# A change to a kernel

A Trainium2 kernel in raw Bass. Each change is traced through the code before it is run; then its result is given, and at the end why.

## The inputs

From the reference program:

~~~python
kernel_name = 'mk_xattn_seq_d1_seqx_r4_2646a0'
~~~

The reference program's inputs, by name, type and shape:

~~~text
x: float32 [2, 1024, 256]
ctx_1024: float32 [2, 77, 256]
L0_xattn_sa_wq: float32 [256, 256]
L0_xattn_sa_bq: float32 [256]
L0_xattn_sa_wk: float32 [256, 256]
L0_xattn_sa_bk: float32 [256]
L0_xattn_sa_wv: float32 [256, 256]
L0_xattn_sa_bv: float32 [256]
L0_xattn_sa_wo: float32 [256, 256]
L0_xattn_sa_bo: float32 [256]
L0_xattn_ca_wq: float32 [256, 256]
L0_xattn_ca_bq: float32 [256]
L0_xattn_ca_wk: float32 [256, 256]
L0_xattn_ca_bk: float32 [256]
L0_xattn_ca_wv: float32 [256, 256]
L0_xattn_ca_bv: float32 [256]
L0_xattn_ca_wo: float32 [256, 256]
L0_xattn_ca_bo: float32 [256]
L0_xattn_ln1_g: float32 [256]
L0_xattn_ln1_b: float32 [256]
L0_xattn_ln2_g: float32 [256]
L0_xattn_ln2_b: float32 [256]
L0_xattn_ln3_g: float32 [256]
L0_xattn_ln3_b: float32 [256]
L0_xattn_router_w: float32 [256, 8]
L0_xattn_router_b: float32 [8]
L0_xattn_e_w1: float32 [8, 256, 1024]
L0_xattn_e_b1: float32 [8, 1024]
L0_xattn_e_w2: float32 [8, 1024, 256]
L0_xattn_e_b2: float32 [8, 256]
~~~

## The kernel

This version passes the check below. Parts that the changes do not touch are left out, as marked.

~~~python
from contextlib import ExitStack
import concourse.bass as bass
from concourse import mybir
P = 128
B, S, D = 2, 1024, 256
SE = 77
H, HD = 16, 16
E, FF = 8, 1024
EPS = 1e-5
KC = D // P
FC = FF // P
T = B * S
NT = T // P
TB = S // P
HH = P // HD
QUAD = 4
QG = 512
NG = S // QG
BANK = 512
VW = 2 * HD
Q_PART = (0, 0, 1, 1, 0, 2)
K_PART = (0, 1, 0, 1, 2, 0)
NGR = len(Q_PART)
R_S = NGR * HD
R_M = R_S + 3
NEG = -1e30
NSLOT = (2 * T + E * (P - 1)) // P
NPARAM = 10
MORE = 11776
class Mark:
    def __init__(self, sem, value):
        self.sem, self.value = sem, value
class Engine:
    def __init__(self, sem):
        self.sem, self.count, self.queue, self.waited = sem, 0, [], {}
    def wait(self, *marks):
        for m in marks:
            if m is not None and self.waited.get(id(m.sem), 0) < m.value:
                self.waited[id(m.sem)] = m.value
                self.queue.append((lambda e, m=m: e.wait_ge(m.sem, m.value), None, 0))
    def do(self, call, *after):
        self.wait(*after)
        self.queue.append((call, None, 0))
    def mark(self, call, *after):
        self.wait(*after)
        self.count += 1
        self.queue.append((call, self.sem, 1))
        return Mark(self.sem, self.count)
    def dma(self, call, stream, *after):
        self.wait(*after)
        stream.count += 16
        self.queue.append((call, stream.sem, 16))
        return Mark(stream.sem, stream.count)
    def run(self, e):
        for call, sem, inc in self.queue:
            made = call(e)
            if sem is not None:
                made.then_inc(sem, inc)
class Stream:
    def __init__(self, sem):
        self.sem, self.count = sem, 0
class Ring:
    def __init__(self, buffers):
        self.buffers, self.free, self.at = buffers, [()] * len(buffers), -1
    def next(self):
        self.at = (self.at + 1) % len(self.buffers)
        free, self.free[self.at] = self.free[self.at], None
        assert free is not None, "a buffer is taken again before it was given back"
# ... lines 69 to 79 stand in the diff
        step()
def build(nc, x, ctx_in, par, wts, router_w, w1, b1, w2, b2, out):
    f32, bf16, i32, u32 = mybir.dt.float32, mybir.dt.bfloat16, mybir.dt.int32, mybir.dt.uint32
    ALU, ACT, AX = mybir.AluOpType, mybir.ActivationFunctionType, mybir.AxisListType
    stack = ExitStack()
    with stack:
        def sb(name, shape, dt=f32):
            return stack.enter_context(nc.sbuf_tensor(name, shape, dt))
        n_sem = [0]
        def stream(name):
            n_sem[0] += 1
            return Stream(stack.enter_context(nc.semaphore(f"dma_{name}_{n_sem[0]}")))
        PE, ACTE, DVE, POOL, SP = (Engine(stack.enter_context(nc.semaphore(f"done_{n}")))
                                   for n in ("pe", "act", "dve", "pool", "sp"))
        parts_d = nc.dram_tensor("parts_scratch", [2 * B * (H // HH), 2, 3, P, S], bf16, kind="Internal").ap()
        negm_d = nc.dram_tensor("negmax_scratch", [2 * B * (H // HH), 3, HH, S], bf16, kind="Internal").ap()
# ... lines 96 to 98 left out
        param = sb("param_rows", [P, NPARAM, D])
        ident = sb("ident", [P, P])
        identb = sb("identb", [P, P], bf16)
        mask_qk = sb("mask_qk", [P, P], bf16)
        b_qk = sb("b_qk", [P, 2, 2, KC])
# ... lines 104 to 107 left out
        mv = sb("mean_var", [P, NT, 2])
        rstd = sb("rstd", [P, NT])
        sdev = sb("sdev", [P, NT])
        pm = sb("part_max", [P, TB, HH, 2])
        negm = sb("neg_max", [P, TB, HH])
        negp = sb("neg_max_parts", [P, TB, 3, HH], bf16)
        negr = sb("neg_max_rest", [P, TB, HH])
        rsum = sb("recip_sum", [P, 2, QUAD, QUAD])
        (A_BV, A_BO, C_BV, C_BO, G1, B1N, G2, B2N, G3, B3N) = range(NPARAM)
        W_WORDS = 2 * E * KC * FF
        arena = sb("arena", [P, W_WORDS])
        more = sb("arena_more", [P, MORE])
        at = {"arena": 0, "more": 0}
        def cut(where, words):
            a = at[where]
            at[where] += words
            whole = arena if where == "arena" else more
            assert at[where] <= whole.shape[1], (where, at[where])
            return whole[:, a:a + words]
        def cut_bf(where, n):
            return cut(where, n // 2).bitcast(bf16)
        w1_sb = arena[:, 0:W_WORDS // 2]
        w2_sb = arena[:, W_WORDS // 2:W_WORDS]
        EW = KC * FF
        ka = [cut_bf("arena", HH * S).rearrange("p (h t) -> p h t", h=HH) for _ in range(2)]
# ... lines 133 to 149 stand in the diff
        at["more"] = 0
        slot_x = [cut("more", D) for _ in range(3)]
        slot_xT = [cut("more", D).rearrange("p (c n) -> p c n", c=KC) for _ in range(2)]
        bias12 = [cut("more", FF + D) for _ in range(3)]
        hid = [cut("more", FF) for _ in range(2)]
# ... lines 155 to 161 stand in the diff
        banks = Ring(work)
        pairs = Ring(st2)
        o_free = [()]
        s_x = [stream("x") for _ in range(B)]
        x_in = [SP.dma(lambda e, b=b: e.dma_start(res[:, b * TB:(b + 1) * TB, :],
                                                  x[b].rearrange("(t p) n -> p t n", p=P)), s_x[b])
                for b in range(B)]
        s_w = stream("w_self")
        for i in range(4):
            w_in = ACTE.dma(lambda e, i=i: e.dma_start(w_self[i], wts[i].rearrange("(c p) n -> p c n", p=P)), s_w)
        s_bc = stream("bias_cols")
        for a in range(2):
            for i in range(2):
                bc_in = SP.dma(lambda e, a=a, i=i: e.dma_start(
# ... lines 176 to 178 left out
        for i, row in enumerate(par["rows"]):
            par_in = SP.dma(lambda e, i=i, row=row: e.dma_start(
                param[:, i, :], row.rearrange("(o n) -> o n", o=1).to_broadcast([P, D])), s_pr)
        par_in = SP.dma(lambda e: e.dma_start(
            rbias[:, :], par["rb"].rearrange("(o n) -> o n", o=1).to_broadcast([P, E])), s_pr)
        s_wc = stream("w_cross")
        for i in range(4):
            wc_in = ACTE.dma(lambda e, i=i: e.dma_start(w_cross[i], wts[4 + i].rearrange("(c p) n -> p c n", p=P)), s_wc)
        wc_in = ACTE.dma(lambda e: e.dma_start(rw[:, :, :], router_w.rearrange("(c p) n -> p c n", p=P)), s_wc)
        wc_in = ACTE.dma(lambda e: e.dma_start(ctxn[0:SE, :, :], ctx_in.rearrange("b s n -> s b n")), s_wc)
# ... lines 189 to 196 left out
        idb_ok = DVE.mark(lambda e: e.tensor_copy(identb[:, :], ident[:, :]), id_ok)
# ... lines 198 to 209 left out
        x_t_free = [()]
        def transpose_tile(t, ready, dst, free, evac):
            i, bank, bfree = banks.next()
            PE.wait(ready, id_ok, *bfree)
# ... lines 214 to 216 left out
            src = bank[:, 0:D].rearrange("p (c n) -> p c n", c=KC)
            if evac is ACTE:
                done = ACTE.mark(lambda e: e.copy(dst, src), m, *free)
            else:
                done = DVE.mark(lambda e: e.tensor_copy(dst, src), m, *free)
            banks.release(i, done)
            return done
        def x_t_steps(b, ready, say):
            def step(t):
                say[t] = transpose_tile(b * TB + t, ready[t], xT[:, :, t * P:(t + 1) * P],
                                        x_t_free[0], ACTE if t % 2 else DVE)
# ... lines 228 to 234 stand in the diff
                self.n, self.cross, self.b, self.hh, self.slot = n, cross, b, hh, n % 2
# ... lines 236 to 242 stand in the diff
                if n0 == 0:
                    box["f"] = f_ring.next()
                fi, f, ffree = box["f"]
                w = min(BANK, n_tok - n0)
                i, bank, bfree = banks.next()
                PE.wait(w_ok, *bfree)
                for m in src_ok(n0, w):
                    PE.wait(m)
                for c in range(KC):
                    m = (PE.mark if c == KC - 1 else PE.do)(lambda e, c=c: e.matmul(
                        bank[:, 0:w], weights[:, c, st.hh * P:(st.hh + 1) * P], src(c, n0, w),
# ... lines 254 to 271 stand in the diff
                for k in range(3):
# ... lines 273 to 278 stand in the diff
                for g in range(NGR):
# ... lines 280 to 290 stand in the diff
                i, bank, bfree = banks.next()
                nk = 1 if st.cross else 4
                rows = SE if st.cross else P
                PE.wait(w_ok, *bfree)
                for k in range(nk):
                    for mk in src_ok((k0 + k) * P, rows):
                        PE.wait(mk)
                    for c in range(KC):
                        m = (PE.mark if k == nk - 1 and c == KC - 1 else PE.do)(lambda e, k=k, c=c: e.matmul(
                            bank[0:rows, k * P:(k + 1) * P], src(c, (k0 + k) * P, rows),
                            weights[:, c, st.hh * P:(st.hh + 1) * P], start=(c == 0), stop=(c == KC - 1)))
                if not st.cross:
                    x_t_free[0] = x_t_free[0] + (m,)
                bias = param[0:rows, row, st.hh * P:(st.hh + 1) * P].rearrange("p (h d) -> p h d", h=HH)
                key = "vac" if st.cross else "va"
                DVE.wait(m, par_in, *slot_free[key][st.slot])
                for k in range(nk):
                    to = vac[st.slot][0:rows, :, 0:HD] if st.cross else va[st.slot][:, k0 + k, :, 0:HD]
                    frm = bank[0:rows, k * P:(k + 1) * P].rearrange("p (h d) -> p h d", h=HH)
                    d = DVE.mark(lambda e, to=to, frm=frm: e.tensor_tensor(to, frm, bias, ALU.add))
                banks.release(i, d)
                st.va_ok = (d, const_ok)
            return [lambda k0=k0: make(k0) for k0 in range(0, 1 if st.cross else TB, 4)]
        def max_steps(st):
            box = {}
            def item(qb, c, w, h0, nh, diagonal):
                i, bank, bfree = banks.next()
                PE.wait(*st.q_ok, *st.k_ok, *bfree, mask_ok, idb_ok)
                for j in range(nh):
                    h = h0 + j
                    m = (PE.mark if j == nh - 1 and not diagonal else PE.do)(lambda e, h=h, j=j: e.matmul(
                        bank[:, j * w:(j + 1) * w], st.qa[0:R_S, h, qb * P:(qb + 1) * P],
                        st.ka[0:R_S, h, c * BANK:c * BANK + w], start=True, stop=not diagonal))
                    if diagonal:
                        m = (PE.mark if j == nh - 1 else PE.do)(lambda e, j=j: e.matmul(
                            bank[:, (j + 1) * w - P:(j + 1) * w], identb[:, :], mask_qk[:, :],
# ... lines 327 to 367 stand in the diff
                    continue
                keys = (qb + 1) * P
                for c in range((keys + BANK - 1) // BANK):
                    w = min(BANK, keys - c * BANK)
                    nh = BANK // w
# ... lines 373 to 382 stand in the diff
            nkb = lambda g: 1 if st.cross else (g + 1) * (QG // P)
            def score(g, quad, kb, pair):
                rows = SE if st.cross else P
# ... lines 386 to 392 stand in the diff
                    k0 = 0 if st.cross else kb * P
                    m = (PE.mark if j == 1 and not diagonal else PE.do)(lambda e, h=h, j=j, k0=k0: e.matmul(
                        ps[0:rows, j, 0:w], st.ka[0:R_M, h, k0:k0 + rows],
                        st.qa[0:R_M, h, g * QG + skip:(g + 1) * QG], start=True, stop=not diagonal))
                    if diagonal:
                        m = (PE.mark if j == 1 else PE.do)(lambda e, j=j: e.matmul(
                            ps[:, j, 0:P], mask_qk[:, :], identb[:, :], start=False, stop=True))
                pi, prob, pfree = pt_ring.next()
# ... lines 401 to 406 stand in the diff
                PE.wait(*st.va_ok, *(o_free[0] if first else ()))
                for pair in range(2):
                    pi, prob, x_ok, rows, skip, w = pending.pop(0)
                    PE.wait(x_ok)
                    for j in range(2):
                        c = pair * 2 + j
                        h = quad * QUAD + c
                        v = vac[st.slot][0:rows, h, :] if st.cross else va[st.slot][:, kb, h, :]
# ... lines 415 to 418 left out
            def normalise(g, quad):
                oi, o, ofree = ot_ring.next()
                if (g + quad) % 2:
                    cp = ACTE.mark(lambda e: e.copy(o, o_ps[:, :]), box["pv"], *ofree)
                else:
                    cp = DVE.mark(lambda e: e.tensor_copy(o, o_ps[:, :]), box["pv"], *ofree)
                o_free[0] = (cp,)
                box[g, quad] = (oi, o, cp)
            def divide(g, quad):
                oi, o, cp = box[g, quad]
                i, bank, bfree = banks.next()
                PE.wait(cp, *bfree)
# ... lines 431 to 438 left out
                DVE.wait(r, *onat_free[st.b])
# ... lines 440 to 464 left out
        def norm_stats(t, src, ready, k):
            m = DVE.mark(lambda e: e.bn_stats(stat[:, k, :], src), ready, *stat_free[k])
            m = DVE.mark(lambda e: e.bn_aggr(mv[:, t, :], stat[:, k, :]), m)
            stat_free[k] = (m,)
            return m
        def norm_scale(t0, n, ready):
            m = ACTE.mark(lambda e: e.activation(sdev[:, t0:t0 + n], mv[:, t0:t0 + n, 1], ACT.Sqrt,
                                                 bias=epsc[:, 0:1]), ready, const_ok)
            return DVE.mark(lambda e: e.reciprocal(rstd[:, t0:t0 + n], sdev[:, t0:t0 + n]), m)
# ... lines 474 to 483 stand in the diff
                tt = b * TB + t
                m_b = POOL.mark(lambda e: e.tensor_tensor(res[:, tt, :], res[:, tt, :], param[:, bo, :], ALU.add),
                                par_in, *x_t_src_free[b])
                i, bank, bfree = banks.next()
                PE.wait(onat_ok[b], *bfree)
                for c in range(KC):
                    m = (PE.mark if c == KC - 1 else PE.do)(lambda e, c=c: e.transpose(
                        bank[:, c * P:(c + 1) * P], onat[b][:, t, c * P:(c + 1) * P], ident[:, :]))
                onat_free[b] = (m,)
                oi, o, ofree = onT_ring.next()
                cp = ACTE.mark(lambda e: e.copy(o, bank[:, 0:D].rearrange("p (c n) -> p c n", c=KC)), m, *ofree)
                banks.release(i, cp)
                i, bank2, bfree = banks.next()
                PE.wait(cp, w_ok, *bfree)
# ... lines 498 to 501 left out
                s = DVE.mark(lambda e: e.tensor_tensor(res[:, tt, :], bank2[:, 0:D], res[:, tt, :], ALU.add), m, m_b)
                banks.release(i, s)
                box["s"] = norm_stats(tt, res[:, tt, :], s, t % 2)
            def scale():
                box["r"] = norm_scale(b * TB, TB, box["s"])
            def apply(t):
                say[t] = norm_apply(b * TB + t, box["r"], g, bn)
            return ([lambda t=t: tile(t) for t in range(TB)] + [scale]
# ... lines 510 to 531 stand in the diff
                i, bank, bfree = banks.next()
                PE.wait(wc_in, id_ok, *bfree)
                for c in range(KC):
                    m = (PE.mark if c == KC - 1 else PE.do)(lambda e, c=c: e.transpose(
                        bank[:, c * P:c * P + SE], ctxn[0:SE, b, c * P:(c + 1) * P], ident[0:SE, 0:SE]))
                d = DVE.mark(lambda e: e.tensor_copy(
                    ctxT[:, b, :, :], bank[:, 0:KC * P].rearrange("p (c n) -> p c n", c=KC)[:, :, 0:SE]), m)
                banks.release(i, d)
# ... lines 540 to 588 stand in the diff
        tbanks = Ring([b for b in work if b is not logit_ps])
        tbanks.free = [banks.free[work.index(b)] for b in tbanks.buffers]
        for t in range(NT):
            i, bank, bfree = tbanks.next()
            PE.wait(norm2[t // TB][t % TB], *bfree)
            for c in range(KC):
                m = (PE.mark if c == KC - 1 else PE.do)(lambda e, c=c, bank=bank, t=t: e.transpose(
                    bank[:, c * P:(c + 1) * P], res[:, t, c * P:(c + 1) * P], ident[:, :]))
            xi, xt, xfree = x2_ring.next()
            cp = ACTE.mark(lambda e, xt=xt, bank=bank: e.copy(xt, bank[:, 0:D].rearrange("p (c n) -> p c n", c=KC)),
                           m, *xfree)
            tbanks.release(i, cp)
            PE.wait(cp, wc_in, *lfree)
            for c in range(KC):
                m = (PE.mark if c == KC - 1 else PE.do)(lambda e, c=c, xt=xt, t=t: e.matmul(
                    logit_ps[:, t * E:(t + 1) * E], xt[:, c, :], rw[:, c, :], start=(c == 0), stop=(c == KC - 1)))
# ... lines 605 to 615 stand in the diff
            spare[0] -= n
            a = spare[1]
            spare[1] += n
            assert spare[0] >= 0
            return more[:, a:a + n].bitcast(dt)
        lg = table(NE).rearrange("p (t e) -> p t e", t=NT)
        top = table(NE).rearrange("p (t e) -> p t e", t=NT)
        topi = table(NE, u32).rearrange("p (t e) -> p t e", t=NT)
# ... lines 624 to 641 left out
        pos = sb("slot", [P, 2, NT], i32)
# ... lines 643 to 678 left out
        wgt_ok = DVE.mark(lambda e: e.tensor_tensor(wgt[:, 1, :], wgt[:, 1, :], wgt[:, 0, :], ALU.mult), m)
# ... lines 680 to 690 left out
        PE.wait(m, tri_ok, *rfree)
# ... lines 692 to 698 left out
        rank_read = m
# ... lines 700 to 703 left out
        for ex in range(1, E):
# ... lines 705 to 715 left out
        pos_ok = DVE.mark(lambda e: e.tensor_copy(pos[:, :, :], posf[:, :, :]), m)
# ... lines 717 to 721 left out
        ej_ok = DVE.mark(lambda e: e.tensor_copy(ej[:, :], ejf[:, :]), m)
# ... lines 723 to 729 left out
        mbanks.free = [(rank_read, logits_ok, lg_ok)] * 3 + [pairs.free[0] + pairs.free[1]] * 2 + [o_free[0]]
        y_free_bank = st2[0]
        hid_ring, act_ring, hidT_ring = Ring(hid), Ring(act), Ring(hidT)
        sx_ring, sxT_ring, b12_ring, sy_ring = Ring(slot_x), Ring(slot_xT), Ring(bias12), Ring(slot_y)
        ybanks = Ring([st2[0][:, 0, :], st2[0][:, 1, :]])
        ybanks.free = [pairs.free[0] + pairs.free[1]] * 2
# ... lines 736 to 739 left out
        tiles = [dict() for _ in range(NSLOT)]
        def load(j):
            t = tiles[j]
            t["xi"], t["x"], free = sx_ring.next()
            t["x_in"] = SP.dma(lambda e: e.dma_start(t["x"], xs_d[j * P:(j + 1) * P, :]), s_sx[t["xi"]],
                               scattered, *more_free, *free)
            t["bi"], t["b"], free = b12_ring.next()
            SP.wait(ej_ok, *free)
            def biases(e, which):
                if which == 0:
                    t["ex"] = e.value_load(ej[0:1, j:j + 1], min_val=0, max_val=E - 1)
                    return e.dma_start(t["b"][:, 0:FF], b1[bass.ds(t["ex"], 1), :].to_broadcast([P, FF]))
                return e.dma_start(t["b"][:, FF:FF + D], b2[bass.ds(t["ex"], 1), :].to_broadcast([P, D]))
            SP.dma(lambda e: biases(e, 0), s_b12[t["bi"]])
            t["b_in"] = SP.dma(lambda e: biases(e, 1), s_b12[t["bi"]])
        def turn(j):
            t = tiles[j]
            i, bank, bfree = mbanks.next()
            PE.wait(t["x_in"], *bfree)
            for c in range(KC):
                m = (PE.mark if c == KC - 1 else PE.do)(lambda e, c=c: e.transpose(
                    bank[:, c * P:(c + 1) * P], t["x"][:, c * P:(c + 1) * P], ident[:, :]))
            sx_ring.release(t["xi"], m)
            t["xTi"], t["xT"], free = sxT_ring.next()
            t["xT_ok"] = ACTE.mark(lambda e: e.copy(
                t["xT"], bank[:, 0:D].rearrange("p (c n) -> p c n", c=KC)), m, *free)
# ... lines 766 to 772 stand in the diff
            for n in range(FF // BANK):
                i, bank, bfree = mbanks.next()
                PE.wait(*bfree)
                for c in range(KC):
                    def mm(e, n=n, c=c, bank=bank):
                        if n == 0 and c == 0:
                            first(e)
                        return e.matmul(bank, t["xT"][:, c, :],
                                        w1_sb[:, bass.ds(t["ex_pe"] * EW + (c * FF + n * BANK), BANK)],
                                        start=(c == 0), stop=(c == KC - 1))
                    m = (PE.mark if c == KC - 1 else PE.do)(mm)
                d = DVE.mark(lambda e, n=n, bank=bank: e.tensor_tensor(
                    hd[:, n * BANK:(n + 1) * BANK], bank, t["b"][:, n * BANK:(n + 1) * BANK], ALU.add),
                    m, t["b_in"], *hfree)
                mbanks.release(i, d)
            sxT_ring.release(t["xTi"], m)
            ai, t["act"], afree = act_ring.next()
# ... lines 790 to 798 stand in the diff
                PE.wait(*bfree)
                for q in range(4):
                    c = half * 4 + q
                    m = (PE.mark if q == 3 else PE.do)(lambda e, q=q, c=c, bank=bank: e.transpose(
                        bank[:, q * P:(q + 1) * P], t["act"][:, c * P:(c + 1) * P], ident[:, :]))
                src = bank.rearrange("p (c n) -> p c n", c=4)
                dst = hT[:, half * 4:half * 4 + 4, :]
                if half == 0:
                    a = ACTE.mark(lambda e, src=src, dst=dst: e.copy(dst, src), m, *tfree)
                else:
                    a = DVE.mark(lambda e, src=src, dst=dst: e.tensor_copy(dst, src), m, *tfree)
# ... lines 810 to 815 stand in the diff
                PE.wait(t["h", c // 4])
# ... lines 817 to 823 stand in the diff
            b12_ring.release(t["bi"], d)
            t["stored"] = ACTE.dma(lambda e: e.dma_start(ys_d[j * P:(j + 1) * P, :], y), s_sy[yi], d)
            sy_ring.release(yi, t["stored"])
        DVE.wait(*more_free)
        ACTE.wait(*more_free)
        load(0)
        turn(0)
        load(1)
# ... lines 832 to 846 stand in the diff
            gi, gt, gfree = g_ring.next()
            for k in range(2):
                got = POOL.dma(lambda e, t=t, k=k, gt=gt: e.indirect_dma_start(
                    gt[:, k, :], None, ys_d, bass.IndirectOffsetOnAxis(ap=pos[:, k, t:t + 1], axis=0)),
                    s_g[gi], *stored, *gfree)
            DVE.wait(got, wgt_ok, scattered)
            m = DVE.mark(lambda e, t=t, gt=gt: e.scalar_tensor_tensor(
# ... lines 854 to 858 left out
        scaled = norm_scale(0, NT, m)
        for t in range(NT):
            m = norm_apply(t, scaled, G3, B3N)
            done = SP.dma(lambda e, t=t: e.dma_start(
                out[t // TB, (t % TB) * P:(t % TB + 1) * P, :], res[:, t, :]), s_out, m)
        SP.wait(done)
        block = stack.enter_context(nc.Block())
        @block.tensor
        def _(e):
            PE.run(e)
        @block.scalar
        def _(e):
            ACTE.run(e)
        @block.vector
        def _(e):
            DVE.run(e)
        @block.gpsimd
        def _(e):
            POOL.run(e)
        @block.sync
        def _(e):
# ... lines 880 to 902 left out
~~~

## The check

Each version is built for the chip and then run in the instruction-level simulator with its race detector on. The run must end, and the outputs must be finite and agree with the reference within bounds. A version can fail by a data race, a semaphore race, a deadlock, NaN or inf, wrong values, a read of memory that it has not written, or a refusal by the build. The simulator fills memory that was never written with NaN and refuses most reads of bytes that still belong to an earlier tile.

## Change 1, to the kernel above

~~~diff
--- before.py
+++ after.py
@@ -69,11 +69,11 @@
         return self.at, self.buffers[self.at], free
     def release(self, i, *marks):
         self.free[i] = marks
-def interleave(main, side):
+def interleave(main, side, end=0.9):
     done = 0
     for i, step in enumerate(main):
         step()
-        while done < len(side) * (i + 1) // len(main):
+        while done < min(len(side), len(side) * (i + 1) // (end * len(main))):
             side[done]()
             done += 1
     for step in side[done:]:
@@ -133,17 +133,17 @@
         va = [cut("arena", TB * HH * VW).rearrange("p (k h v) -> p k h v", k=TB, h=HH) for _ in range(2)]
         w_self = [cut("arena", KC * D).rearrange("p (c n) -> p c n", c=KC) for _ in range(4)]
         qa = [cut_bf("arena", HH * S).rearrange("p (h t) -> p h t", h=HH) for _ in range(2)]
-        w_cross = [cut("arena", KC * D).rearrange("p (c n) -> p c n", c=KC) for _ in range(4)]
+        pt = [cut("arena", 2 * QG).rearrange("p (j q) -> p j q", j=2) for _ in range(4)]
+        f_sb = [cut("arena", S)]
         kac = [cut_bf("arena", HH * 80).rearrange("p (h t) -> p h t", h=HH) for _ in range(2)]
         vac = [cut("arena", HH * VW).rearrange("p (h v) -> p h v", h=HH) for _ in range(2)]
         ctxT = cut("arena", B * KC * SE).rearrange("p (b c n) -> p b c n", b=B, c=KC)
+        w_cross = [cut("arena", KC * D).rearrange("p (c n) -> p c n", c=KC) for _ in range(4)]
         ot = [cut("arena", QG) for _ in range(2)]
         ctxn = ot[0].rearrange("p (b n) -> p b n", b=B)
         onT = [cut("arena", D).rearrange("p (c n) -> p c n", c=KC) for _ in range(2)]
         xT = cut("more", KC * T // 2).rearrange("p (c n) -> p c n", c=KC)
-        pt = [cut("arena", 2 * QG).rearrange("p (j q) -> p j q", j=2) for _ in range(4)]
         onat = [cut("more", TB * D).rearrange("p (t n) -> p t n", t=TB) for _ in range(2)]
-        f_sb = [cut("arena", S)]
         part_sb = [[cut_bf("more", S) for _ in range(3)] for _ in range(2)]
         mT = cut_bf("more", S)
         y_sb = [cut("more", D) for _ in range(2)]
@@ -155,7 +155,9 @@
         act = [cut("more", FF) for _ in range(2)]
         hidT = [cut("more", FF).rearrange("p (c n) -> p c n", c=FC) for _ in range(1)]
         slot_y = [cut("more", D) for _ in range(2)]
-        gath = [cut("more", 2 * D).rearrange("p (k n) -> p k n", k=2) for _ in range(2)]
+        gath_more = [more[:, a:a + 2 * D] for a in range(0, at["more"] - 2 * D + 1, 2 * D)]
+        gath = [cut("more", 2 * D) for _ in range(2)]
+        gath_ring = [g.rearrange("p (k n) -> p k n", k=2) for g in gath + gath_more]
         st2 = [stack.enter_context(nc.psum_tensor(f"score_pair{i}", [P, 2, BANK], f32)) for i in range(2)]
         o_ps = stack.enter_context(nc.psum_tensor("out_acc", [P, BANK], f32))
         work = [stack.enter_context(nc.psum_tensor(f"work{i}", [P, BANK], f32))[:, :] for i in range(3)]
@@ -228,7 +230,7 @@
             return [lambda t=t: step(t) for t in range(TB)]
         f_ring, part_ring = Ring(f_sb), Ring(part_sb)
         slot_free = {"qa": [(), ()], "ka": [(), ()], "va": [(), ()], "kac": [(), ()], "vac": [(), ()]}
-        mT_free, pm_free, negp_free = [()], [()], [()]
+        mT_free, pm_free, negp_free = [(), ()], [(), ()], [(), ()]
         s_part = {}
         class Stage:
             def __init__(self, n, cross, b, hh):
@@ -236,7 +238,9 @@
                 self.keys = SE if cross else S
                 self.ka = (kac if cross else ka)[self.slot]
                 self.qa = qa[self.slot]
-                self.va_ok = self.q_ok = self.k_ok = self.m_ok = ()
+                self.loads = []
+                self.va_ok = self.q_ok = self.k_ok = ()
+                self.m_ok = [(), ()]
         def project_steps(st, which, src, n_tok, src_ok, weights, w_ok):
             box = {}
             def make(n0):
@@ -254,18 +258,21 @@
                         start=(c == 0), stop=(c == KC - 1)))
                 if which == 0:
                     x_t_free[0] = x_t_free[0] + (m,)
+                if n0 == 0:
+                    box["p"] = part_ring.next()
+                part, pfree = box["p"][1:]
+                bias = b_qk[:, int(st.cross), which, st.hh:st.hh + 1]
+                ACTE.do(lambda e: e.activation(part[0][:, n0:n0 + w], bank[:, 0:w], ACT.Identity, bias=bias),
+                        m, bc_in, *pfree)
                 box["made"] = ACTE.mark(lambda e: e.activation(
-                    f[:, n0:n0 + w], bank[:, 0:w], ACT.Identity,
-                    bias=b_qk[:, int(st.cross), which, st.hh:st.hh + 1]), m, bc_in, *ffree)
+                    f[:, n0:n0 + w], bank[:, 0:w], ACT.Identity, bias=bias), *ffree)
                 banks.release(i, box["made"])
             def split():
                 fi, f, _ = box["f"]
-                pi, part, pfree = part_ring.next()
+                pi, part, pfree = box["p"]
                 a, p = f[:, 0:n_tok], [q[:, 0:n_tok] for q in part]
-                POOL.wait(box["made"], *pfree)
-                m = POOL.mark(lambda e: e.tensor_copy(p[0], a))
-                m = POOL.mark(lambda e: e.tensor_tensor(a, a, p[0], ALU.subtract), m)
-                m = POOL.mark(lambda e: e.tensor_copy(p[1], a), m)
+                m = POOL.mark(lambda e: e.tensor_tensor(a, a, p[0], ALU.subtract), box["made"])
+                m = ACTE.mark(lambda e: e.copy(p[1], a), m)
                 m = POOL.mark(lambda e: e.tensor_tensor(p[2], a, p[1], ALU.subtract), m)
                 f_ring.release(fi, m)
                 out_s = s_part.setdefault(("out", pi), stream("parts_out"))
@@ -273,6 +280,8 @@
                     stored = SP.dma(lambda e, k=k: e.dma_start(parts_d[st.n, which, k, :, 0:n_tok], p[k]),
                                     out_s, m)
                 part_ring.release(pi, stored)
+                box["stored"] = stored
+            def load():
                 into = (st.qa, st.ka)[which]
                 key = "qa" if which == 0 else ("kac" if st.cross else "ka")
                 in_s = s_part.setdefault((key, st.slot), stream(f"{key}_in"))
@@ -280,11 +289,12 @@
                     loaded = SP.dma(lambda e, g=g: e.dma_start(
                         into[g * HD:(g + 1) * HD, :, 0:n_tok],
                         parts_d[st.n, which, (Q_PART, K_PART)[which][g], :, 0:n_tok]
-                        .rearrange("(h d) t -> d h t", d=HD)), in_s, stored, *slot_free[key][st.slot])
+                        .rearrange("(h d) t -> d h t", d=HD)), in_s, box["stored"], *slot_free[key][st.slot])
                 if which == 0:
                     st.q_ok = (loaded,)
                 else:
                     st.k_ok = (loaded, const_ok)
+            st.loads.append(load)
             return [lambda n0=n0: make(n0) for n0 in range(0, n_tok, BANK)] + [split]
         def v_steps(st, src, src_ok, weights, w_ok, row):
             def make(k0):
@@ -327,41 +337,49 @@
                             start=False, stop=True))
                 src = bank[:, 0:nh * w].rearrange("p (j k) -> p j k", j=nh)
                 r = DVE.mark(lambda e: e.tensor_reduce(pm[:, qb, h0:h0 + nh, c], src, AX.X, ALU.max),
-                             m, *pm_free[0])
+                             m, *pm_free[qb * P // QG])
                 banks.release(i, r)
                 box["r"] = r
-            def gather():
-                flat = negm[:, :, :].rearrange("p t h -> p (t h)")
+            def gather(g):
+                tl = slice(g * TB // NG, (g + 1) * TB // NG)
                 if st.cross:
                     m = DVE.mark(lambda e: e.tensor_scalar(
-                        negm[:, :, :], pm[:, :, :, 0], -1.0, None, ALU.mult), box["r"])
+                        negm[:, tl, :], pm[:, tl, :, 0], -1.0, None, ALU.mult), box["r"])
                 else:
                     m = DVE.mark(lambda e: e.tensor_reduce(
-                        negm[:, :, :], pm[:, :, :, :], AX.X, ALU.max, negate=True), box["r"])
-                pm_free[0] = (m,)
-                p = [negp[:, :, k, :] for k in range(3)]
-                m = DVE.mark(lambda e: e.tensor_copy(p[0], negm[:, :, :]), m, *negp_free[0])
-                m = DVE.mark(lambda e: e.tensor_tensor(negr[:, :, :], negm[:, :, :], p[0], ALU.subtract), m)
-                m = DVE.mark(lambda e: e.tensor_copy(p[1], negr[:, :, :]), m)
-                m = DVE.mark(lambda e: e.tensor_tensor(p[2], negr[:, :, :], p[1], ALU.subtract), m)
+                        negm[:, tl, :], pm[:, tl, :, :], AX.X, ALU.max, negate=True), box["r"])
+                pm_free[g] = (m,)
+                p = [negp[:, tl, k, :] for k in range(3)]
+                m = DVE.mark(lambda e: e.tensor_copy(p[0], negm[:, tl, :]), m, *negp_free[g])
+                m = DVE.mark(lambda e: e.tensor_tensor(negr[:, tl, :], negm[:, tl, :], p[0], ALU.subtract), m)
+                m = DVE.mark(lambda e: e.tensor_copy(p[1], negr[:, tl, :]), m)
+                m = DVE.mark(lambda e: e.tensor_tensor(p[2], negr[:, tl, :], p[1], ALU.subtract), m)
+                box["neg"] = m
+            def lay(g):
                 i, bank, bfree = banks.next()
-                rows = bank[0:3 * HH, :].bitcast(bf16)
-                PE.wait(m, idb_ok, *bfree)
-                for t in range(TB):
-                    t_m = (PE.mark if t == TB - 1 else PE.do)(lambda e, t=t: e.transpose(
-                        rows[:, t * P:(t + 1) * P], negp[:, t, :, :].rearrange("p k h -> p (k h)"), identb[:, :]))
-                negp_free[0] = (t_m,)
-                m = ACTE.mark(lambda e: e.copy(mT[0:3 * HH, :], rows), t_m, *mT_free[0])
+                rows = bank[0:3 * HH, 0:QG // 2].bitcast(bf16)
+                PE.wait(box["neg"], idb_ok, *bfree)
+                for t in range(QG // P):
+                    m = (PE.mark if t == QG // P - 1 else PE.do)(lambda e, t=t: e.transpose(
+                        rows[:, t * P:(t + 1) * P],
+                        negp[:, g * (QG // P) + t, :, :].rearrange("p k h -> p (k h)"), identb[:, :]))
+                negp_free[g] = (m,)
+                cols = slice(g * QG, (g + 1) * QG)
+                m = ACTE.mark(lambda e: e.copy(mT[0:3 * HH, cols], rows), m, *mT_free[g])
                 banks.release(i, m)
-                s = s_part.setdefault(("negm", 0), stream("negm_out"))
+                s = s_part.setdefault(("negm", g), stream("negm_out"))
                 stored = SP.dma(lambda e: e.dma_start(
-                    negm_d[st.n].rearrange("k h t -> (k h) t"), mT[0:3 * HH, :]), s, m)
-                mT_free[0] = (stored,)
-                s2 = s_part.setdefault(("negm_in", st.slot), stream("negm_in"))
-                st.m_ok = (SP.dma(lambda e: e.dma_start(st.qa[R_S:R_M, :, :], negm_d[st.n]), s2, stored,
-                                  *slot_free["qa"][st.slot]),)
+                    negm_d[st.n].rearrange("k h t -> (k h) t")[:, cols], mT[0:3 * HH, cols]), s, m)
+                mT_free[g] = (stored,)
+                s2 = s_part.setdefault(("negm_in", st.slot, g), stream("negm_in"))
+                st.m_ok[g] = (SP.dma(lambda e: e.dma_start(st.qa[R_S:R_M, :, cols], negm_d[st.n][:, :, cols]),
+                                     s2, stored, *slot_free["qa"][st.slot]),)
             steps = []
             for qb in range(TB):
+                if qb == TB // NG:
+                    steps.append(lambda: gather(0))
+                if qb == TB // NG + 1:
+                    steps.append(lambda: lay(0))
                 if st.cross:
                     steps += [lambda qb=qb, h0=h0: item(qb, 0, SE, h0, HH // 2, False)
                               for h0 in range(0, HH, HH // 2)]
@@ -373,10 +391,11 @@
                     last = (c + 1) * BANK >= keys
                     steps += [lambda qb=qb, c=c, w=w, h0=h0, nh=nh, last=last: item(qb, c, w, h0, nh, last)
                               for h0 in range(0, HH, nh)]
-            return steps + [gather]
+            return steps + [lambda: gather(1), lambda: lay(1)]
         pt_ring, ot_ring = Ring(pt), Ring(ot)
         rs_ring = Ring([rsum[:, i] for i in range(2)])
         onat_ok = {}
+        pt_done = [None]
         onat_free = [(), ()]
         def attend_steps(st):
             steps, pending, box = [], [], {}
@@ -386,7 +405,7 @@
                 skip = 0 if st.cross else max(0, kb * P - g * QG)
                 w = QG - skip
                 i, ps, free = pairs.next()
-                PE.wait(*st.q_ok, *st.k_ok, *st.m_ok, *free)
+                PE.wait(*st.q_ok, *st.k_ok, *st.m_ok[g], *free)
                 diagonal = not st.cross and kb * P >= g * QG
                 for j in range(2):
                     h = quad * QUAD + pair * 2 + j
@@ -401,6 +420,7 @@
                 x_ok = ACTE.mark(lambda e: e.activation(
                     prob[0:rows, :, 0:w], ps[0:rows, :, 0:w], ACT.Exp, scale=float(HD) ** -0.5), m, *pfree)
                 pairs.release(i, x_ok)
+                pt_done[0] = x_ok
                 pending.append((pi, prob, x_ok, rows, skip, w))
             def weigh(g, quad, kb):
                 first, last = kb == 0, kb == nkb(g) - 1
@@ -474,10 +494,10 @@
         def norm_apply(t, scaled, g, b, dst=None):
             src = res[:, t, :]
             dst = src if dst is None else dst
-            m = DVE.mark(lambda e: e.tensor_scalar(src, src, mv[:, t, 0:1], rstd[:, t:t + 1],
-                                                   ALU.subtract, ALU.mult), scaled)
-            m = POOL.mark(lambda e: e.tensor_tensor(src, src, param[:, g, :], ALU.mult), m, par_in)
-            return POOL.mark(lambda e: e.tensor_tensor(dst, src, param[:, b, :], ALU.add), m)
+            m = DVE.mark(lambda e: e.scalar_tensor_tensor(
+                src, src, mv[:, t, 0:1], param[:, g, :], ALU.subtract, ALU.mult), scaled, par_in)
+            return DVE.mark(lambda e: e.scalar_tensor_tensor(
+                dst, src, rstd[:, t:t + 1], param[:, b, :], ALU.mult, ALU.add), m)
         def project_out_steps(b, w_o, w_ok, bo, g, bn, say):
             box = {}
             def tile(t):
@@ -510,22 +530,28 @@
                     + [lambda t=t: apply(t) for t in range(TB)])
         x_t_src_free = {}
         xt_ok = {}
-        def self_prep(st, first):
-            steps = []
-            if first:
-                say = [None] * TB
-                xt_ok[st.b] = say
-                steps += x_t_steps(st.b, [x_in[st.b]] * TB, say)
-                def note():
-                    x_t_src_free[st.b] = tuple(say)
-                    x_t_free[0] = ()
-                steps.append(note)
-            src = lambda c, n0, w: xT[:, c, n0:n0 + w]
-            ok = lambda n0, w: xt_ok[st.b][n0 // P:(n0 + w) // P]
-            steps += project_steps(st, 0, src, S, ok, w_self[0], w_in)
-            steps += project_steps(st, 1, src, S, ok, w_self[1], w_in)
-            steps += v_steps(st, src, ok, w_self[2], w_in, A_BV)
-            return steps + max_steps(st)
+        def turn_steps(b, ready):
+            say = [None] * TB
+            xt_ok[b] = say
+            def note():
+                x_t_src_free[b] = tuple(say)
+                x_t_free[0] = ()
+            return x_t_steps(b, ready, say) + [note]
+        def x_src(st):
+            return (lambda c, n0, w: xT[:, c, n0:n0 + w],
+                    lambda n0, w: xt_ok[st.b][n0 // P:(n0 + w) // P])
+        def ctx_src(st):
+            return lambda c, n0, w: ctxT[:, st.b, c, n0:n0 + w], lambda n0, w: ctx_ok
+        def qk_steps(st):
+            src, ok = x_src(st)
+            w, w_ok = (w_cross, wc_in) if st.cross else (w_self, w_in)
+            ksrc, kok = ctx_src(st) if st.cross else (src, ok)
+            return (project_steps(st, 1, ksrc, st.keys, kok, w[1], w_ok)
+                    + project_steps(st, 0, src, S, ok, w[0], w_ok))
+        def vl_steps(st):
+            src, ok = ctx_src(st) if st.cross else x_src(st)
+            w, w_ok, row = (w_cross, wc_in, C_BV) if st.cross else (w_self, w_in, A_BV)
+            return [lambda: [load() for load in st.loads]] + v_steps(st, src, ok, w[2], w_ok, row)
         ctx_ok = []
         def ctx_steps():
             def step(b):
@@ -540,49 +566,42 @@
                 ctx_ok.append(d)
                 ot_ring.release(0, d)
             return [lambda b=b: step(b) for b in range(B)]
-        def cross_prep(st, first, norm_say):
-            steps = []
-            csrc = lambda c, n0, w: ctxT[:, st.b, c, n0:n0 + w]
-            cok = lambda n0, w: ctx_ok
-            steps += project_steps(st, 1, csrc, SE, cok, w_cross[1], wc_in)
-            steps += v_steps(st, csrc, cok, w_cross[2], wc_in, C_BV)
-            if first:
-                say = [None] * TB
-                xt_ok[st.b] = say
-                steps += x_t_steps(st.b, norm_say, say)
-                def note():
-                    x_t_src_free[st.b] = tuple(say)
-                    x_t_free[0] = ()
-                steps.append(note)
-            src = lambda c, n0, w: xT[:, c, n0:n0 + w]
-            ok = lambda n0, w: xt_ok[st.b][n0 // P:(n0 + w) // P]
-            steps += project_steps(st, 0, src, S, ok, w_cross[0], wc_in)
-            return steps + max_steps(st)
         stages = [Stage(n, n >= 4, (n // 2) % 2, n % 2) for n in range(8)]
         norm1 = [[None] * TB for _ in range(B)]
         norm2 = [[None] * TB for _ in range(B)]
         out1 = lambda b: project_out_steps(b, w_self[3], w_in, A_BO, G1, B1N, norm1[b])
         out2 = lambda b: project_out_steps(b, w_cross[3], wc_in, C_BO, G2, B2N, norm2[b])
-        for s in self_prep(stages[0], True) + ctx_steps():
-            s()
-        interleave(attend_steps(stages[0]), self_prep(stages[1], False))
-        interleave(attend_steps(stages[1]), self_prep(stages[2], True))
-        interleave(attend_steps(stages[2]), out1(0) + self_prep(stages[3], False))
-        interleave(attend_steps(stages[3]), cross_prep(stages[4], True, norm1[0]))
-        self_done = Mark(PE.sem, PE.count)
-        interleave(attend_steps(stages[4]), cross_prep(stages[5], False, None) + out1(1))
-        self_w_done = Mark(PE.sem, PE.count)
-        s_e = stream("w1_early")
-        early = 2 * (HH * S // 2 + TB * HH * VW) // EW
         w1_v = w1.rearrange("e (c p) f -> p e c f", p=P)
         w2_v = w2.rearrange("e (c p) n -> p e c n", p=P)
         w1_s = w1_sb.rearrange("p (e c f) -> p e c f", e=E, c=KC)
         w2_s = w2_sb.rearrange("p (e c n) -> p e c n", e=E, c=FC)
+        for s in (turn_steps(0, [x_in[0]] * TB) + qk_steps(stages[0]) + vl_steps(stages[0])
+                  + qk_steps(stages[1]) + ctx_steps() + max_steps(stages[0])):
+            s()
+        interleave(attend_steps(stages[0]), vl_steps(stages[1]) + turn_steps(1, [x_in[1]] * TB)
+                   + qk_steps(stages[2]) + max_steps(stages[1]))
+        interleave(attend_steps(stages[1]), vl_steps(stages[2]) + qk_steps(stages[3]) + max_steps(stages[2]))
+        interleave(attend_steps(stages[2]), vl_steps(stages[3]) + out1(0) + turn_steps(0, norm1[0])
+                   + qk_steps(stages[4]) + max_steps(stages[3]))
+        interleave(attend_steps(stages[3]), vl_steps(stages[4]) + qk_steps(stages[5]) + max_steps(stages[4]))
+        interleave(attend_steps(stages[4]), vl_steps(stages[5]) + out1(1) + max_steps(stages[5])
+                   + turn_steps(1, norm1[1]) + qk_steps(stages[6]))
+        self_done = Mark(PE.sem, PE.count)
+        s_e = stream("w1_early")
+        early = 2 * (HH * S // 2 + TB * HH * VW) // EW + 1
         for ex in range(early):
-            early_in = SP.dma(lambda e, ex=ex: e.dma_start(w1_s[:, ex], w1_v[:, ex]), s_e, self_w_done)
-        interleave(attend_steps(stages[5]), cross_prep(stages[6], True, norm1[1]))
-        interleave(attend_steps(stages[6]), out2(0) + cross_prep(stages[7], False, None))
-        for s in attend_steps(stages[7]) + out2(1):
+            early_in = SP.dma(lambda e, ex=ex: e.dma_start(w1_s[:, ex], w1_v[:, ex]), s_e, self_done)
+        interleave(attend_steps(stages[5]), vl_steps(stages[6]) + qk_steps(stages[7]) + max_steps(stages[6]))
+        interleave(attend_steps(stages[6]), vl_steps(stages[7]) + max_steps(stages[7]) + out2(0))
+        for s in attend_steps(stages[7]):
+            s()
+        attend_done = (Mark(PE.sem, PE.count), pt_done[0])
+        s_l = stream("w_late")
+        for ex in range(early, E):
+            late_in = SP.dma(lambda e, ex=ex: e.dma_start(w1_s[:, ex], w1_v[:, ex]), s_l, *attend_done)
+        for ex in range(E - 1):
+            late_in = SP.dma(lambda e, ex=ex: e.dma_start(w2_s[:, ex], w2_v[:, ex]), s_l, *attend_done)
+        for s in out2(1):
             s()
         x2_ring = onT_ring
         i_l, logit_ps, lfree = banks.next()
@@ -605,11 +624,8 @@
             x2_ring.release(xi, m)
         logits_ok = m
         attention_done = m
-        s_l = stream("w_late")
-        for ex in range(early, E):
-            late_in = SP.dma(lambda e, ex=ex: e.dma_start(w1_s[:, ex], w1_v[:, ex]), s_l, attention_done, cp)
-        for ex in range(E):
-            late_in = SP.dma(lambda e, ex=ex: e.dma_start(w2_s[:, ex], w2_v[:, ex]), s_l)
+        s_last = stream("w_last")
+        last_in = SP.dma(lambda e: e.dma_start(w2_s[:, E - 1], w2_v[:, E - 1]), s_last, attention_done, cp)
         NE = NT * E
         spare = [2 * D * len(gath), MORE - 2 * D * len(gath)]
         def table(n, dt=f32):
@@ -766,7 +782,7 @@
             mbanks.release(i, t["xT_ok"])
         def up(j):
             t = tiles[j]
-            PE.wait(t["xT_ok"], ej_ok, early_in, late_in)
+            PE.wait(t["xT_ok"], ej_ok, early_in, late_in, last_in)
             hi, hd, hfree = hid_ring.next()
             def first(e):
                 t["ex_pe"] = e.value_load(ej[0:1, j:j + 1], min_val=0, max_val=E - 1)
@@ -790,9 +806,10 @@
             t["ai"] = ai
             t["act_ok"] = ACTE.mark(lambda e: e.activation(t["act"], hd, ACT.Gelu), d, *afree)
             hid_ring.release(hi, t["act_ok"])
-        def down(j):
+        def turn_hidden(j):
             t = tiles[j]
-            ti, hT, tfree = hidT_ring.next()
+            t["hTi"], t["hT"], tfree = hidT_ring.next()
+            hT = t["hT"]
             PE.wait(t["act_ok"])
             for half in range(2):
                 i, bank, bfree = mbanks.next()
@@ -810,6 +827,9 @@
                 mbanks.release(i, a)
                 t["h", half] = a
             act_ring.release(t["ai"], m)
+        def down(j):
+            t = tiles[j]
+            hT = t["hT"]
             i, bank, bfree = ybanks.next()
             PE.wait(*bfree)
             for c in range(FC):
@@ -817,7 +837,7 @@
                 m = (PE.mark if c == FC - 1 else PE.do)(lambda e, c=c: e.matmul(
                     bank[:, 0:D], hT[:, c, :], w2_sb[:, bass.ds(t["ex_pe"] * EW + c * D, D)],
                     start=(c == 0), stop=(c == FC - 1)))
-            hidT_ring.release(ti, m)
+            hidT_ring.release(t["hTi"], m)
             yi, y, yfree = sy_ring.next()
             d = DVE.mark(lambda e: e.tensor_tensor(y, bank[:, 0:D], t["b"][:, FF:FF + D], ALU.add), m, *yfree)
             ybanks.release(i, d)
@@ -832,15 +852,19 @@
         for j in range(NSLOT):
             if j + 1 < NSLOT:
                 turn(j + 1)
+            if j >= 1:
+                turn_hidden(j - 1)
             up(j)
             if j >= 1:
                 down(j - 1)
             if j + 2 < NSLOT:
                 load(j + 2)
+        turn_hidden(NSLOT - 1)
         down(NSLOT - 1)
-        g_ring = Ring(gath)
-        g_ring.free = [(pos_ok, wgt_ok, rank_read)] * 2
-        s_g = [stream("gather") for _ in gath]
+        g_ring = Ring(gath_ring)
+        g_ring.free = [(pos_ok, wgt_ok, rank_read, Mark(DVE.sem, DVE.count), Mark(ACTE.sem, ACTE.count),
+                        Mark(PE.sem, PE.count))] * len(gath_ring)
+        s_g = [stream("gather") for _ in gath_ring]
         s_out = stream("out")
         stored = [tiles[NSLOT - 1]["stored"], tiles[NSLOT - 2]["stored"]]
         for t in range(NT):
~~~

### Trace

1. The diff, in order.
- `interleave`: side steps are paced to finish at 90% of the main ones.
- Arena: `pt` and `f_sb` move forward, `w_cross` moves behind `ctxT`. `gath_ring` gains views over the start of `more`.
- The mT/pm/negp frees and `m_ok` become one per query half.
- `project_steps`: ACT writes `part[0]` directly, ACT makes `p[1]`, and loads move to a separate `load`.
- `gather` splits into `gather(g)` and `lay(g)`, working on half the columns.
- `norm_apply` becomes two DVE `scalar_tensor_tensor` operations.
- The prep order is rebuilt from `turn_steps`, `qk_steps`, `vl_steps`.
- `early` is one larger. The `s_l` loads move ahead of `out2(1)`, and `s_last` carries the last w2 expert.
- MoE: `turn_hidden` splits off from `down`. The gather ring has more buffers and waits.

2. Pacing. With `end=0.9`, `min(len(side), ...)` stops `done` at `len(side)`, and leftovers run afterwards. No index passes the list.

3. Arena offsets, in words. `ka` 2 × 8·1024/2 = 8192, ending at 8192. `va` 2 × 8·8·32 = 4096, ending at 12288. `w_self` 4 × 512, ending at 14336. `qa` 8192, ending at 22528. `pt` 4 × 1024, ending at 26624. `f_sb` ends at 27648. `kac` 2 × 320, ending at 28288. `vac` 2 × 256, ending at 28800. `ctxT` 2·2·77 = 308, ending at 29108. `w_cross` 4 × 512, ending at 31156. `ot` ends at 32180, `onT` at 32692. The arena has 32768 words, so 76 words (304 bytes) per partition remain and the `cut` assertion holds.

4. `more` in its second layout: 768 + 512 + 3840 + 2048 + 2048 + 1024 + 512 = 10752, and `gath` adds 1024 to reach exactly 11776 = `MORE`. `gath_more` has starts 0, 512, ..., 10240, so 21 views, all below 10752. They overlay MoE buffers. The new free tuple has the DVE, ACT and PE counts after the last `down`, and the gather also waits on `*stored`, which covers the two `slot_y` stores. The DMA writes of slots and biases were consumed by those engines. Ordered.

5. Part buffers. Is `p[0]` finished before POOL reads it? For a query, ACT handles n0 = 0 and n0 = 512, each a `do` on `part[0]` followed by a `mark` on `f`. POOL waits on `box["made"]`. The Trainium skill, on PSUM, calls the ScalarE and VectorE queues strict FIFO, so the first activation precedes the marked one. `*pfree` waits for the old store before ACT writes. ACT then writes `p[1]` after POOL's subtraction mark, and POOL's last subtraction waits on that copy. `f_ring` is released in `split` before the next projection's `next()`, so its assertion holds.

6. Load timing. `vl_steps` evaluates `st.loads` only when its lambda runs, after `qk_steps` has filled both entries. Stage 2's load runs within `attend_steps(stages[1])`, after stage 0 finished with slot 0. `box["stored"]` was set by the preceding `split`. Stage 4's K and Q likewise precede `vl_steps(stages[4])`. That chain closes.

7. xT reuse. The K projection adds nothing to `x_t_free`, but it now precedes Q on PE, and Q appends its mark. Values append theirs too. `turn_steps(1)` comes after `vl_steps(stages[1])`, so its copies wait for those readers.

8. Half maxima. `gather(0)` follows the items of qb 0..3 and `lay(0)` those of qb 4. It reads `negp` tiles 0..3 into `rows` of 24 by 512 bf16, which is 256 fp32 words. `g = 1` handles tiles 4..7. `score` waits on `st.m_ok[g]` for the same columns. At execution time `m_ok` has both entries, since `max_steps` for the stage finished in the previous interleave or, for stage 0, in the loop before the first one. Does anything overwrite `box["neg"]` between `gather(0)` and `lay(0)`? Only `gather(1)` would, and it comes later.

9. Normalise. (x − mean)·gain, then ·rstd + bias, is the former expression regrouped. Both pointer scalars are [P,1] fp32 and all tensors are in SBUF on 128 partitions. The DVE second operation waits for the first's mark.

10. Early weights. `early = 2*(4096+2048)//2048 + 1 = 7`, so w1 experts 0..6 fill words 0..14335. That is exactly `ka`, `va` and `w_self`. `self_done` is taken after stage 4's interleave, which contains `out1(1)`, the last reader of `w_self[3]`. This closes.

11. Late weights. w1 expert 7 fills 14336..16383, in `qa`; `attend_done` is past its last reader. w2 expert `ex` starts at 16384 + 2048·ex. Expert 0 covers 16384..18431, expert 3 covers 22528..24575 (in `pt`, where `pt_done` orders the ACT writes), and expert 6 covers 28672..30719. The loop is `for ex in range(E - 1)`, so expert 6 is included.

12. What lives in 28672..30719? The tail of `vac`, `ctxT`, and `w_cross` from 29108. `w_cross[0..2]` occupy 29108..30643 and are dead after the projections. `w_cross[3]` occupies 30644..31155. Its first 76 words, 30644..30719 (c = 0, columns 0..75), lie inside expert 6.

13. Is `w_cross[3]` still needed? `out2 = lambda b: project_out_steps(b, w_cross[3], wc_in, ...)`, and `for s in out2(1): s()` comes after the loads are queued. The loads wait only for `*attend_done`, namely `Mark(PE.sem, PE.count)` taken before any instruction of `out2(1)`, and the last exponential. PE in `out2(1)` waits on `cp` and `w_ok`, which is `wc_in`, the old load. The matmul lines are left out, but they multiply by the `w_o` they are handed. Nothing makes SP wait for those reads or makes PE wait for this store.

14. Does position in the SP queue help? SP is a separate engine, and its earlier DMAs give no dependency on PE's later reads. The removed form had `attention_done, cp` on the first late load, behind all of `out2(1)`; here only expert 7's `last_in` keeps that wait. Expert 7 starts at 30720, so it guards the remaining part of `w_cross[3]`, `ot` and `onT` but not the 76 words.

15. MoE remainder. `up` waits on `early_in`, `late_in` and `last_in`, and `down` follows on PE. `turn_hidden(j-1)` takes the single `hidT` after `down(j-2)` released it. Closed.

16. Weighing. The only fault found is the w2 expert 6 DMA writing words 30644..30719 while PE's `out2(1)` reads them as `w_cross[3]`, unordered on every schedule. If the write lands first, batch 1's output projection is also wrong, but the race detector should report the pair first. The forecast is a data race.

Verdict before the run: it fails with a data race (chance of passing: 4 in 100).

### Result

The version failed with a data race.

~~~text
RaceCondition: Single-core race (core 0)
WRITE(arena) without proper synchronization with prior op READ(arena) which is PE instruction #2535, but this WRITE is only synchronized with PE instructions through #2532. The current op is SDMA packets on HWDGE queue of SP (qSPDynamicHW) engines 0,1,2,3,4,5,6,7,8,9,10,11,12,13,14,15 (#207 on engine 0).
Prior Instruction I-3327 :  PE Matmult wait:S[done_act]>=344 out=[dt.float32@work2_set:[[512, 128], [1, 256]]] in=[dt.float32@arena_set+30644:[[32768, 128], [1, 256]], dt.float32@arena_set+32180:[[32768, 128], [1, 128]]] start_tensor_calc=True stop_tensor_calc=False tile_size=(128, 128) tile_position=(0, 0) 
Current Instruction I-11803 :  SP DMACopy out=[dt.float32@arena_set+28672:[[32768, 128], [256, 8], [1, 256]]] in=[dt.float32@in_L0_xattn_e_w2_set+1572864:[[256, 128], [32768, 8], [1, 256]]] queue=qSPDynamicHW mode=Copy oob_is_err=True cce_op=AluOpType.bypass single_packet=False ant_dge_precooked=True  update:S[dma_w_late_73]+=16
~~~

## Trying a fix

Steps 12 and 13 found this fault. The SP write from `arena` word 28672 is w2 expert 6; PE instruction #2535 reads `w_cross[3]` from 30644 in `out2(1)`, beyond the #2532 that `attend_done` covers. Starting `w_cross[3]` at 30720 leaves it to expert 7, whose load already waits for `attention_done, cp`.

~~~diff
--- before.py
+++ after.py
@@ -139,4 +139,5 @@
         vac = [cut("arena", HH * VW).rearrange("p (h v) -> p h v", h=HH) for _ in range(2)]
         ctxT = cut("arena", B * KC * SE).rearrange("p (b c n) -> p b c n", b=B, c=KC)
+        at["arena"] = W_WORDS - EW - 3 * KC * D
         w_cross = [cut("arena", KC * D).rearrange("p (c n) -> p c n", c=KC) for _ in range(4)]
         ot = [cut("arena", QG) for _ in range(2)]
~~~

The new start is 32768 - 2048 - 1536 = 29184, 76 words past `ctxT`, so `w_cross[3]` starts at 30720, outside expert 6. `ot` then starts at 31232, `onT` at 32256 and the cuts end at 32768, exactly the size that the assertion allows. Experts 0 to 5 of w2 stay clear of later readers. The risk is a second fault in the reordered preparation or gather that this race hid; the closed trace steps make that unlikely. Chance of passing: 88 in 100.

The patched version passed the check.

The run confirms the repair in the simulator; the patched version was not run on a chip. The patch cures the fault: no load queued before `out2(1)` now covers `w_cross[3]`, no wait is added, and expert 6 keeps its early place. It gives up the 76 spare words of the arena. Another place to mend is the loop: end it at `E - 2` and load expert 6 on `s_last`, giving up that expert's early load; this form was not run.

## Why change 1 failed

A write must be ordered after every earlier read of the same bytes. The Trainium skill's architecture overview adds that engines run in parallel and synchronise only through semaphores.

Before the change, the first late load waited for `attention_done, cp`, and all the others stood behind it in the SP queue, so none was issued before `out2(1)` had read its weights.

On hardware the result could be wrong too: if the load lands first, batch 1's cross output projection multiplies partly by w2 data. The chip case was not run.

The trace in hindsight. The verdict before the run was right, and for the right cause. Steps 11 to 14 decided it and hold: the word range of each expert, the part of a live buffer inside one of them, and a wait taken too early.

Step 13 rested partly on left-out matmul lines, and the message settles that they read `w_cross[3]`. The patched version's pass also supports the closures in steps 5 to 10 and 15, since it keeps those lines; it settles them for the simulator only.

To carry over. When a load over reused memory is moved ahead of remaining work, compute the word range of each load and compare it with every buffer that work still reads or writes; a region boundary that cuts a live buffer leaves part of it under the earlier wait.
